# A change to a kernel

A Trainium2 kernel in Tile for eight cores. Each change is traced through the code before it is run; then its result is given, and at the end why.

## The reference

~~~python
import numpy as np
import jax
import jax.numpy as jnp
def _softmax(x, axis=-1):
    return jax.nn.softmax(x, axis=axis)
def _gelu(x):
    return jax.nn.gelu(x, approximate=True)
def _silu(x):
    return jax.nn.silu(x)
def _sigmoid(x):
    return jax.nn.sigmoid(x)
def _layernorm(x, axis=-1, eps=1e-05):
    m = jnp.mean(x, axis=axis, keepdims=True)
    v = jnp.var(x, axis=axis, keepdims=True)
    return (x - m) / jnp.sqrt(v + eps)
def _scatter_add(tgt, idx, src, axis=0):
    return tgt.at[idx].add(src)
def _segment_sum(src, seg, n):
    return jax.ops.segment_sum(src, seg, n)
kernel_name = 'mk_flamingo_gated_d1_seqx_r8_ebb956'
def setup_float32(seed: int=0):
    np.random.seed(seed)
    _w = jnp.asarray
    def _rec_inputs():
        import jax
        import jax.numpy as jnp
        _rk = jax.random.key(0)
        x = -0.0002928 + 1 * jax.random.normal(jax.random.fold_in(_rk, 1), (32, 100, 128), jnp.float32)
        _lenS = 100 - jax.random.randint(jax.random.fold_in(_rk, 7), (32,), 0, max(1, 100 // 4) + 1, jnp.int32)
        _lenS2 = 1444 - jax.random.randint(jax.random.fold_in(_rk, 8), (32,), 0, max(1, 1444 // 4) + 1, jnp.int32)
        _ctx_1024P = jax.random.normal(jax.random.fold_in(_rk, 11), (32, 16, 128), jnp.float32)
        _ctx_1024c = jax.random.dirichlet(jax.random.fold_in(_rk, 511), 0.3 * jnp.ones((16,), jnp.float32), (32, 1444))
        _ctx_1024t = jnp.einsum('bsk,bkd->bsd', _ctx_1024c, _ctx_1024P)
        _ctx_1024t = _ctx_1024t * jax.lax.rsqrt(jnp.mean(jnp.square(_ctx_1024t)) + 1e-12) * 0.953939
        ctx_1024 = -0.000292821 + 1.00034 * (_ctx_1024t + 0.3 * jax.random.normal(jax.random.fold_in(_rk, 611), (32, 1444, 128), jnp.float32))
        _g = jax.random.normal(jax.random.fold_in(_rk, 9001), (2, 1), jnp.float32)
        _g = jnp.sign(_g) * jnp.maximum(jnp.abs(_g), 1.0) + (_g == 0) * 1.0
        g_xattn = _g[0]
        g_ffn = _g[1]
        return (x, ctx_1024, g_xattn, g_ffn)
    x, ctx_1024, g_xattn, g_ffn = _rec_inputs()
    def _L0_xattn_setup():
        import jax, jax.numpy as jnp
        import numpy as np
        HIDDEN = 128
        HEADS = 16
        HEAD_DIM = HIDDEN // HEADS
        SCALE = 1.0 / np.sqrt(HEAD_DIM).astype(np.float32)
        key = jax.random.key(0)
        ks = jax.random.split(key, 8)
        b, t = (2, 256)
        x = jax.random.normal(ks[0], (b, t, HIDDEN), dtype=jnp.float32)
        context = x
        s = 0.02
        Wq = jax.random.normal(ks[1], (HIDDEN, HIDDEN), dtype=jnp.float32) * s
        Wk = jax.random.normal(ks[2], (HIDDEN, HIDDEN), dtype=jnp.float32) * s
        Wv = jax.random.normal(ks[3], (HIDDEN, HIDDEN), dtype=jnp.float32) * s
        Wo = jax.random.normal(ks[4], (HIDDEN, HIDDEN), dtype=jnp.float32) * s
        bo = jnp.zeros((HIDDEN,), dtype=jnp.float32)
        return {'x': x, 'context': context, 'Wq': Wq, 'Wk': Wk, 'Wv': Wv, 'Wo': Wo, 'bo': bo}
    _L0_xattn_all = _L0_xattn_setup()
    _L0_xattn_in = {k: v for k, v in _L0_xattn_all.items() if k in ('Wq', 'Wk', 'Wv', 'Wo', 'bo')}
    del _L0_xattn_all
    def _L0_ffn_setup():
        import jax, jax.numpy as jnp
        import numpy as np
        HIDDEN = 128
        NUM_EXPERTS = 8
        TOP_K = 2
        key = jax.random.key(0)
        k_x, k_r, k_w1, k_w2 = jax.random.split(key, 4)
        x = jax.random.normal(k_x, (4, 256, HIDDEN), dtype=jnp.float32)
        router_w = jax.random.normal(k_r, (NUM_EXPERTS, HIDDEN), dtype=jnp.float32) * HIDDEN ** (-0.5)
        w1 = jax.random.normal(k_w1, (NUM_EXPERTS, HIDDEN, 2 * HIDDEN), dtype=jnp.float32) * HIDDEN ** (-0.5)
        w2 = jax.random.normal(k_w2, (NUM_EXPERTS, 2 * HIDDEN, HIDDEN), dtype=jnp.float32) * (2 * HIDDEN) ** (-0.5)
        return {'x': x, 'router_w': router_w, 'w1': w1, 'w2': w2}
    _L0_ffn_all = _L0_ffn_setup()
    _L0_ffn_in = {k: v for k, v in _L0_ffn_all.items() if k in ('router_w', 'w1', 'w2')}
    del _L0_ffn_all
    return {'x': x, 'ctx_1024': ctx_1024, 'g_xattn': g_xattn, 'g_ffn': g_ffn, 'L0_xattn_Wq': _L0_xattn_in['Wq'], 'L0_xattn_Wk': _L0_xattn_in['Wk'], 'L0_xattn_Wv': _L0_xattn_in['Wv'], 'L0_xattn_Wo': _L0_xattn_in['Wo'], 'L0_xattn_bo': _L0_xattn_in['bo'], 'L0_ffn_router_w': _L0_ffn_in['router_w'], 'L0_ffn_w1': _L0_ffn_in['w1'], 'L0_ffn_w2': _L0_ffn_in['w2']}
def reference_float32(x, ctx_1024, g_xattn, g_ffn, L0_xattn_Wq, L0_xattn_Wk, L0_xattn_Wv, L0_xattn_Wo, L0_xattn_bo, L0_ffn_router_w, L0_ffn_w1, L0_ffn_w2):
    import jax
    import jax.numpy as jnp
    def _L0_xattn_ref(x, context, Wq, Wk, Wv, Wo, bo):
        import jax, jax.numpy as jnp
        import numpy as np
        HIDDEN = 128
        HEADS = 16
        HEAD_DIM = HIDDEN // HEADS
        SCALE = 1.0 / np.sqrt(HEAD_DIM).astype(np.float32)
        b, t, c = x.shape
        kv_t = context.shape[1]
        q = x @ Wq.T
        k = context @ Wk.T
        v = context @ Wv.T
        q = q.reshape(b, t, HEADS, HEAD_DIM).transpose(0, 2, 1, 3)
        k = k.reshape(b, kv_t, HEADS, HEAD_DIM).transpose(0, 2, 1, 3)
        v = v.reshape(b, kv_t, HEADS, HEAD_DIM).transpose(0, 2, 1, 3)
        scores = jnp.einsum('bhqd,bhkd->bhqk', q, k) * SCALE
        causal = jnp.tril(jnp.ones((t, kv_t), dtype=bool))
        scores = jnp.where(causal[None, None, :, :], scores, -jnp.inf)
        probs = jax.nn.softmax(scores, axis=-1)
        y = jnp.einsum('bhqk,bhkd->bhqd', probs, v)
        y = y.transpose(0, 2, 1, 3).reshape(b, t, c)
        return y @ Wo.T + bo
    def _L0_ffn_ref(x, router_w, w1, w2):
        import jax, jax.numpy as jnp
        import numpy as np
        HIDDEN = 128
        NUM_EXPERTS = 8
        TOP_K = 2
        bsz, seq, hidden = x.shape
        tokens = x.reshape(-1, hidden)
        logits = tokens @ router_w.T
        topk_vals, topk_idx = jax.lax.top_k(logits, TOP_K)
        weights = jax.nn.softmax(topk_vals, axis=-1)
        h = jnp.einsum('td,edf->etf', tokens, w1)
        h = jax.nn.gelu(h, approximate=False)
        out_all = jnp.einsum('etf,efd->etd', h, w2)
        out_ted = jnp.transpose(out_all, (1, 0, 2))
        gathered = jnp.take_along_axis(out_ted, topk_idx[:, :, None], axis=1)
        output = jnp.sum(weights[:, :, None] * gathered, axis=1)
        return output.reshape(bsz, seq, hidden)
    x = x + jnp.tanh(g_xattn[0]) * _L0_xattn_ref(_layernorm(x, axis=-1), ctx_1024, L0_xattn_Wq, L0_xattn_Wk, L0_xattn_Wv, L0_xattn_Wo, L0_xattn_bo)
    x = x + jnp.tanh(g_ffn[0]) * _L0_ffn_ref(_layernorm(x, axis=-1), L0_ffn_router_w, L0_ffn_w1, L0_ffn_w2)
    return x
_drawn_inputs = setup_float32
def setup_float32(seed=0):
    import zlib
    import numpy as np
    out = dict(_drawn_inputs(seed))
    spreads = {'L0_xattn_bo': (0.0, 0.1)}
    factors = {'L0_xattn_Wq': 8.0, 'L0_xattn_Wk': 8.0}
    for name, (base, spread) in spreads.items():
        noise = np.random.default_rng([zlib.crc32(name.encode()), seed]).standard_normal(out[name].shape)
        drawn = base * np.exp(spread * noise) if base else spread * noise
        out[name] = jnp.asarray(drawn.astype(out[name].dtype))
    for name, factor in factors.items():
        out[name] = (out[name] * factor).astype(out[name].dtype)
    return out
def setup_inputs():
    return {k: jnp.asarray(v).astype(jnp.bfloat16) for k, v in setup_float32(0).items()}
def reference(**inputs):
    out = reference_float32(**{k: v.astype(jnp.float32) for k, v in inputs.items()})
    return jax.tree.map(lambda v: v.astype(jnp.bfloat16), out)
~~~

## The kernel

This version passes the check below.

~~~python
import numpy as np
from concourse import bass, mybir
F32 = mybir.dt.float32
BF = mybir.dt.bfloat16
ALU = mybir.AluOpType
ACT = mybir.ActivationFunctionType
ENG = mybir.EngineType
CORES = ("core_a", "core_b", "hbm")
NB, T, D, E = 4, 100, 128, 8
NK = 448
def input_shard_spec():
    return {"x": (CORES, None, None), "ctx_1024": (CORES, None, None)}
def kernel(tc, ins, outs):
    nc = tc.nc
    x, ctx, out = ins["x"], ins["ctx_1024"], outs[0]
    SCALE = float(1.0 / np.sqrt(np.float32(8)))
    uid = [0]
    with (
        tc.sbuf_pool(name="sb", bufs=1) as sb,
        tc.psum_pool(name="ps", bufs=1) as ps,
        tc.manual_schedule(engines={ENG.PE, ENG.Activation, ENG.DVE, ENG.Pool, ENG.SP}),
    ):
        def bank(k, shape, dt=F32, nb=1):
            uid[0] += 1
            n = int(np.prod(shape[1:]))
            t = ps.tile(
                [128, nb * (512 if dt == F32 else 1024)], dt, offset=2048 * k, name=f"b{k}_{uid[0]}"
            )
            v = t[0 : shape[0], 0:n]
            if len(shape) == 3:
                v = v.rearrange("p (a b) -> p a b", a=shape[1])
            elif len(shape) == 4:
                v = v.rearrange("p (a b c) -> p a b c", a=shape[1], b=shape[2])
            return v
        def S(shape, dt, nm):
            return sb.tile(shape, dt, name=nm)
        xt = S([T, 2, 2, D], BF, "xt")
        nc.sync.dma_start(
            out=xt[:].rearrange("p h j d -> p h (j d)"),
            in_=x.rearrange("b t d -> (b t d)").rearrange("(h p f) -> p h f", h=2, p=T),
        )
        ct = S([T, 4, D], BF, "ct")
        nc.scalar.dma_start(
            out=ct[:].rearrange("q r d -> q (r d)"),
            in_=ctx[:, 0:T, :].rearrange("b (p r) d -> b p (r d)", r=4),
        )
        wa = {n: S([D, D], BF, "wa" + n) for n in ["Wk", "Wq", "Wv", "Wo"]}
        nc.sync.dma_start(out=wa["Wk"][:], in_=ins["L0_xattn_Wk"][:, :])
        nc.sync.dma_start(out=wa["Wq"][:], in_=ins["L0_xattn_Wq"][:, :])
        nc.scalar.dma_start(out=wa["Wv"][:], in_=ins["L0_xattn_Wv"][:, :])
        gs = S([T, 2], BF, "gs")
        nc.sync.dma_start(out=gs[:, 0:1], in_=ins["g_xattn"][:].partition_broadcast(T))
        nc.sync.dma_start(out=gs[:, 1:2], in_=ins["g_ffn"][:].partition_broadcast(T))
        bo = S([T, D], BF, "bo")
        nc.sync.dma_start(out=bo[:], in_=ins["L0_xattn_bo"][:].partition_broadcast(T))
        rw = S([E, D], BF, "rw")
        nc.sync.dma_start(out=rw[:], in_=ins["L0_ffn_router_w"][:, :])
        nc.sync.dma_start(out=wa["Wo"][:], in_=ins["L0_xattn_Wo"][:, :])
        w1s = S([D, E, 256], BF, "w1s")
        nc.sync.dma_start(out=w1s[:], in_=ins["L0_ffn_w1"].rearrange("e d f -> d e f"))
        w2s = S([128, E, 2, D], BF, "w2s")
        nc.sync.dma_start(
            out=w2s[:].rearrange("p e c d -> p e (c d)"),
            in_=ins["L0_ffn_w2"].rearrange("e (p c) d -> p e (c d)", c=2),
        )
        warm_in = S([128, 512], BF, "warm_in")
        nc.vector.memset(warm_in[:], 0.0)
        def warm(n, k, cols=512):
            w = bank(k, [128, cols])
            for _ in range(n):
                nc.tensor.matmul(w, warm_in[:, 0:128], warm_in[:, 0:cols], start=True, stop=True)
        scr = S([1, 2], F32, "scr")
        nc.vector.memset(scr[:], 0.0)
        nc.scalar.activation(scr[:, 1:2], scr[:, 0:1], ACT.Exp)
        identb = S([128, 128], BF, "identb")
        nc.gpsimd.memset(identb[:], 1.0)
        nc.gpsimd.affine_select(
            identb[:], identb[:], pattern=[[-1, 128]], compare_op=ALU.is_equal, fill=0.0, base=0, channel_multiplier=1
        )
        tri = S([128, 64], BF, "tri")
        nc.vector.memset(tri[:], 1.0)
        for hh in range(2):
            tv = tri[64 * hh : 64 * hh + 64, :]
            nc.gpsimd.affine_select(
                tv, tv, pattern=[[1, 64]], compare_op=ALU.is_ge, fill=0.0, base=0, channel_multiplier=-1
            )
        ntri = S([128, 36], BF, "ntri")
        nc.vector.memset(ntri[:], 0.0)
        for hh in range(2):
            tv = ntri[64 * hh : 64 * hh + 64, :]
            nc.gpsimd.affine_select(
                tv, tv, pattern=[[1, 36]], compare_op=ALU.is_ge, fill=-1e30, base=0, channel_multiplier=-1
            )
        hm3 = S([128, 4, 4], F32, "hm3")
        nc.vector.memset(hm3[:], 1.0)
        nc.gpsimd.affine_select(
            hm3[:], hm3[:], pattern=[[-32, 4], [-8, 4]], compare_op=ALU.is_ge, fill=0.0, base=0, channel_multiplier=1
        )
        nc.gpsimd.affine_select(
            hm3[:], hm3[:], pattern=[[32, 4], [8, 4]], compare_op=ALU.is_ge, fill=0.0, base=7, channel_multiplier=-1
        )
        sts = S([T, 4, 2, 9], F32, "sts")
        nc.vector.memset(sts[:], 0.0)
        nc.vector.memset(sts[:, :, :, 8:9], 128.0 * 1e-5)
        mhalf = S([T, 1], F32, "mhalf")
        nc.vector.memset(mhalf[:], -0.5)
        identf = S([128, 128], F32, "identf")
        nc.vector.tensor_copy(identf[:], identb[:])
        hm = S([128, 4], F32, "hm")
        nc.vector.tensor_reduce(
            hm[:], hm3[:].rearrange("p g j -> p j g"), axis=mybir.AxisListType.X, op=ALU.max
        )
        ctT = S([D, NK], BF, "ctT")
        nc.vector.memset(ctT[:, 400:NK], 0.0)
        vx = S([128, 4, 16, 9], BF, "vx")
        nc.vector.memset(vx[:, :, :, 8:9], 1.0)
        pA = [[S([128, 828], BF, f"pA{h}{g}") for g in range(2)] for h in range(2)]
        pB = [[S([128, 288], BF, f"pB{h}{g}") for g in range(2)] for h in range(2)]
        for h in range(2):
            for g in range(2):
                nc.vector.memset(pA[h][g][:, 800:828], 0.0)
        hTs = [S([128, 2, 428], BF, f"hT{i}") for i in range(3)]
        for i in range(3):
            nc.vector.memset(hTs[i][:, :, 400:428], 0.0)
        def ln_apply(dst, src, mv, rs):
            for j in range(2):
                nc.vector.tensor_scalar(
                    dst[:, j, :], src[:, j, :], mv[:, j, 0:1], rs[:, j : j + 1], ALU.subtract, ALU.mult
                )
        def ln_bn(src, i):
            for j in range(2):
                nc.vector.bn_stats(sts[:, i, j, 0:6], src[:, j, :])
        def ln_agg(i):
            mv = S([T, 2, 2], F32, f"mv{i}")
            for j in range(2):
                nc.vector.bn_aggr(mv[:, j, :], sts[:, i, j, :])
            return mv
        def ln_pow(mv, i):
            rs = S([T, 2], F32, f"rs{i}")
            nc.gpsimd.tensor_tensor(rs[:], mv[:, :, 1], mhalf[:].to_broadcast([T, 2]), ALU.pow)
            return mv, rs
        xc = [S([T, 2, D], BF, f"xc{h}") for h in range(2)]
        def ln_center(h, src, mv):
            for j in range(2):
                nc.vector.tensor_scalar(xc[h][:, j, :], src[:, j, :], mv[:, j, 0:1], None, ALU.subtract)
        def ln_scale(h, dst, rs):
            for j in range(2):
                nc.vector.tensor_scalar(dst[:, j, :], xc[h][:, j, :], rs[:, j : j + 1], None, ALU.mult)
        def wtrans(n, k, eng):
            p = bank(k, [128, D], BF)
            nc.tensor.transpose(p, wa[n][:], identb[:])
            w = S([128, D], BF, n + "T")
            eng(w[:], p)
            return w[:]
        qx = [S([128, 2, 4, T], BF, f"qx{h}") for h in range(2)]
        xn = [S([T, 2, D], BF, f"xn{h}") for h in range(2)]
        def query_T(h, copy):
            px = bank(6, [128, 2, T], BF)
            for j in range(2):
                nc.tensor.transpose(px[:, j, :], xn[h][:, j, :], identb[0:T, 0:T])
            xnT = S([128, 2 * T], BF, f"xnT{h}")
            copy(xnT[:].rearrange("p (t j) -> p j t", j=2), px)
            return xnT
        def q_mm(xnT, k):
            psq = bank(k, [128, 2, T])
            nc.tensor.matmul(psq.rearrange("p b t -> p (b t)"), WqT, xnT[:], start=True, stop=True)
            return psq
        warm(6, 7)
        pst = bank(0, [128, 4, T], BF)
        for r in range(4):
            nc.tensor.transpose(pst[:, r, :], ct[:, r, :], identb[0:T, 0:T])
        nc.scalar.copy(
            ctT[:, 0:400].rearrange("p (b q r) -> p r b q", b=4, r=4), pst.rearrange("p r (b q) -> p r b q", b=4)
        )
        ln_bn(xt[:, 0, :, :], 0)
        ln10 = ln_pow(ln_agg(0), 0)
        ln_bn(xt[:, 1, :, :], 1)
        mv1 = ln_agg(1)
        WkT = wtrans("Wk", 1, nc.vector.tensor_copy)
        ln11 = ln_pow(mv1, 1)
        selg = S([E, 4, 128], BF, "selg")
        nc.gpsimd.memset(selg[:], 1.0)
        nc.gpsimd.affine_select(
            selg[:], selg[:], pattern=[[-1, 4], [0, 128]], compare_op=ALU.is_equal, fill=0.0, base=-4,
            channel_multiplier=1,
        )
        WqT = wtrans("Wq", 2, nc.scalar.copy)
        psk = bank(4, [128, NK])
        nc.tensor.matmul(psk, WkT, ctT[:], start=True, stop=True)
        kT = S([128, NK], BF, "kT")
        nc.scalar.copy(kT[:], psk)
        ln_apply(xn[0], xt[:, 0, :, :], *ln10)
        xnT0 = query_T(0, nc.vector.tensor_copy)
        WvT = wtrans("Wv", 3, nc.scalar.copy)
        ln_apply(xn[1], xt[:, 1, :, :], *ln11)
        rst = S([E, 6], F32, "rst")
        rmv = S([E, 2], F32, "rmv")
        rwc = S([E, D], F32, "rwc")
        rwT = S([D, E], F32, "rwT")
        phg = S([T, 1], F32, "phg")
        warm(1, 7)
        q0a = q_mm(xnT0, 7)
        q0b = q_mm(xnT0, 2)
        psv = bank(5, [128, 2, 2, D])
        for hf in range(2):
            for ab in range(2):
                for bi in range(2):
                    k0 = (2 * hf + bi) * T + 64 * ab
                    nc.tensor.matmul(
                        psv[64 * bi : 64 * bi + 64, hf, ab, :], ctT[:, k0 : k0 + 64], WvT, start=True, stop=True
                    )
        for i in range(2):
            nc.vector.tensor_scalar(qx[0][:, :, i, :], q0a, hm[:, i : i + 1], None, ALU.mult)
        for i in range(2, 4):
            nc.scalar.mul(qx[0][:, :, i, :], q0b, hm[:, i : i + 1])
        xnT1 = query_T(1, nc.vector.tensor_copy)
        nc.vector.bn_stats(rst[:], rw[:])
        tg = S([T, 2], F32, "tg")
        nc.scalar.activation(tg[:], gs[:], ACT.Tanh)
        nc.scalar.copy(vx[:, :, :, 0:8], psv.rearrange("p h a (n d) -> p (h a) n d", d=8))
        def stile(k):
            uid[0] += 1
            return ps.tile([128, 2, 512], F32, offset=2048 * k, name=f"s{uid[0]}")
        def scores(h, gp, which, k):
            s = stile(k)
            for gi in range(2):
                g = 2 * gp + gi
                r = slice(32 * g, 32 * g + 32)
                if which == 1:
                    nc.tensor.matmul(
                        s[:, gi, 0:144].rearrange("p (j t) -> p j t", j=4), identb[:],
                        ntri[:].unsqueeze(1).to_broadcast([128, 4, 36]), start=True, stop=False,
                    )
            for gi in range(2):
                g = 2 * gp + gi
                r = slice(32 * g, 32 * g + 32)
                for bi in range(2):
                    k0 = (2 * h + bi) * T
                    o = slice(64 * bi, 64 * bi + 64)
                    if which == 0:
                        nc.tensor.matmul(
                            s[o, gi, 0:400], kT[r, k0 : k0 + 64],
                            qx[h][r, bi, :, :].rearrange("p j t -> p (j t)"), start=True, stop=True,
                        )
                    else:
                        nc.tensor.matmul(
                            s[o, gi, 0:144], kT[r, k0 + 64 : k0 + 128], qx[h][r, bi, :, 64:T],
                            start=False, stop=True,
                        )
            return s
        def expo(h, gp, which, s):
            n = 400 if which == 0 else 144
            p = (pA if which == 0 else pB)[h][gp]
            nc.scalar.activation(
                p[:, 0 : 2 * n].rearrange("p (g f) -> p g f", g=2), s[:, :, 0:n], ACT.Exp, scale=SCALE
            )
        def mask(h, gp):
            v = pA[h][gp][:, 0:800].rearrange("p (g t) -> p g t", g=8)[:, :, 0:64]
            nc.vector.tensor_tensor(v, v, tri[:].unsqueeze(1).to_broadcast([128, 8, 64]), ALU.mult)
        def pv(h, gp, ab, y):
            for hh in range(8):
                hd = gp * 8 + hh
                for bi in range(2):
                    if ab == 0:
                        rr = slice(64 * bi, 64 * bi + 64)
                        nc.tensor.matmul(
                            y[:, bi, 9 * hd : 9 * hd + 9], pA[h][gp][rr, hh * T : hh * T + 128],
                            vx[rr, 2 * h, hd, :], start=(hd == 0), stop=False,
                        )
                    else:
                        rr = slice(64 * bi, 64 * bi + 36)
                        nc.tensor.matmul(
                            y[64:T, bi, 9 * hd : 9 * hd + 9], pB[h][gp][rr, hh * 36 : hh * 36 + 36],
                            vx[rr, 2 * h + 1, hd, :], start=False, stop=False,
                        )
        def pv_close(h, y):
            for bi in range(2):
                rr = slice(64 * bi, 64 * bi + 64)
                nc.tensor.matmul(
                    y[:, bi, 144:153], pA[h][0][rr, 0:128], vx[rr, 2 * h, 0, :], start=False, stop=True
                )
        rD = S([T, 2, 2, 16], F32, "rD")
        yn = [S([T, 2, D], BF, f"yn{h}") for h in range(2)]
        yT = [S([128, T, 2], BF, f"yT{h}") for h in range(2)]
        x1 = [S([T, 2, D], F32, f"x1{h}") for h in range(2)]
        x2 = [S([T, 2, D], BF, f"x2{h}") for h in range(2)]
        x2T = [S([128, 2, T], BF, f"x2T{h}") for h in range(2)]
        x1F = [S([128, 2, T], F32, f"x1F{h}") for h in range(2)]
        yv = lambda p: p[0:T, :, 0:144].rearrange("p b (h n) -> p b h n", n=9)
        def norm_a(h, pyf):
            nc.vector.reciprocal(rD[:, h, :, :], yv(pyf)[:, :, :, 8])
        def norm_b(h, pyf):
            nc.vector.tensor_tensor(
                yn[h][:].rearrange("p b (n d) -> p b n d", d=8), yv(pyf)[:, :, :, 0:8],
                rD[:, h, :, :].unsqueeze(3).to_broadcast([T, 2, 16, 8]), ALU.mult,
            )
        def y_T(h, k, copy):
            p = bank(k, [128, 2, T], BF)
            for bi in range(2):
                nc.tensor.transpose(p[:, bi, :], yn[h][:, bi, :], identb[0:T, 0:T])
            copy(yT[h][:].rearrange("p t j -> p (t j)"), p.rearrange("p b t -> p (b t)"))
        def wo(h, k):
            p = bank(k, [T, 2, D])
            for j in range(2):
                nc.tensor.matmul(p[:, j, :], yT[h][:, :, j], WoT, start=True, stop=True)
            return p
        def resid(h, p):
            nc.vector.scalar_tensor_tensor(x1[h][:], p, tg[:, 0:1], xb[:, h, :, :], ALU.mult, ALU.add)
        def x1_T(h, k, copy):
            p = bank(k, [128, 2, T])
            for j in range(2):
                nc.tensor.transpose(p[:, j, :], x1[h][:, j, :], identf[0:T, 0:T])
            copy(x1F[h][:], p)
        def x2_T(h, k, copy):
            p = bank(k, [128, 2, T], BF)
            for j in range(2):
                nc.tensor.transpose(p[:, j, :], x2[h][:, j, :], identb[0:T, 0:T])
            copy(x2T[h][:], p)
        rt = [dict(
            m8=S([T, 2, 8], F32, f"m8{h}"), dl=S([T, 2], F32, f"dl{h}"),
            th=S([T, 2], F32, f"th{h}"), s=S([T, 2, E], F32, f"s{h}"), q=S([T, 2, E], F32, f"q{h}"),
        ) for h in range(2)]
        bc = lambda ap: ap.to_broadcast([T, 2, E])
        def logits(h, k):
            lg = bank(k, [T, 2, E])
            for j in range(2):
                nc.tensor.matmul(lg[:, j, :], x1F[h][:, j, :], rwT[:], start=True, stop=True)
            return lg
        def router_a(h, lg, rs):
            r = rt[h]
            for j in range(2):
                nc.vector.max(r["m8"][:, j, :], lg[:, j, :])
            for j in range(2):
                nc.vector.tensor_scalar(
                    r["dl"][:, j : j + 1], r["m8"][:, j, 0:1], r["m8"][:, j, 1:2], rs[:, j : j + 1],
                    ALU.subtract, ALU.mult,
                )
        def router_q(h, lg):
            r = rt[h]
            nc.vector.tensor_tensor(r["s"][:], lg, bc(r["m8"][:, :, 1:2]), ALU.is_ge)
            nc.vector.tensor_tensor(r["q"][:], lg, bc(r["m8"][:, :, 0:1]), ALU.is_equal)
            nc.vector.scalar_tensor_tensor(r["q"][:], r["q"][:], 2.0, r["s"][:], ALU.mult, ALU.subtract)
        def router_pool(h, lg, rs):
            r = rt[h]
            tt = nc.gpsimd.tensor_tensor
            for j in range(2):
                nc.vector.max(r["m8"][:, j, :], lg[:, j, :])
            tt(r["dl"][:], r["m8"][:, :, 0], r["m8"][:, :, 1], ALU.subtract)
            tt(r["dl"][:], r["dl"][:], rs[:], ALU.mult)
            nc.vector.tensor_tensor(r["s"][:], lg, bc(r["m8"][:, :, 1:2]), ALU.is_ge)
            nc.vector.tensor_tensor(r["q"][:], lg, bc(r["m8"][:, :, 0:1]), ALU.is_equal)
            tt(r["q"][:], r["q"][:], r["q"][:], ALU.add)
            tt(r["q"][:], r["q"][:], r["s"][:], ALU.subtract)
        def router_pool2(h):
            r = rt[h]
            tt = nc.gpsimd.tensor_tensor
            tt(r["q"][:], r["q"][:], bc(r["th"][:].unsqueeze(2)), ALU.mult)
            tt(wg[h][:], r["q"][:], r["s"][:], ALU.add)
        def router_b(h):
            r = rt[h]
            nc.scalar.activation(r["th"][:], r["dl"][:], ACT.Tanh, scale=0.5)
        wg = [S([T, 2, E], F32, f"wg{h}") for h in range(2)]
        def router_c(h):
            r = rt[h]
            for j in range(2):
                nc.vector.scalar_tensor_tensor(
                    wg[h][:, j, :], r["q"][:, j, :], r["th"][:, j : j + 1], r["s"][:, j, :], ALU.mult, ALU.add
                )
        wgT = S([E, 2 * T], BF, "wgT")
        gb = S([128, 4, 200], BF, "gb")
        def gate_T(k, copy):
            p = bank(k, [E, 2, T])
            for j in range(2):
                nc.tensor.transpose(p[:, j, :], wg[1][:, j, :], identf[0:T, 0:T])
            copy(wgT[:], p.rearrange("p j t -> p (j t)"))
        def gate_bc(i, k, copy):
            p = bank(k, [128, 2, 200])
            for e in range(2):
                nc.tensor.matmul(p[:, e, :], selg[:, 2 * i + e, :], wgT[:], start=True, stop=True)
            copy(gb[:, 2 * i : 2 * i + 2, :], p)
        def mm1(h, ep):
            p = stile(2 * (ep % 2))
            for ei in range(2):
                for c in range(2):
                    nc.tensor.matmul(
                        p[:, ei, c * 200 : c * 200 + 200],
                        w1s[:, 2 * ep + ei, :].rearrange("p (f c) -> p c f", c=2)[:, c, :],
                        x2T[h][:].rearrange("p j t -> p (j t)"),
                        start=True, stop=True,
                    )
            return p
        def gelu(u, p):
            nc.scalar.activation(hTs[u % 3][:, :, 0:400], p[:, :, 0:400], ACT.Gelu)
        def gate(u, i, n):
            v = hTs[u % 3][:, i % 2 : i % 2 + n, 0:400].rearrange("p e (c t) -> p e c t", c=2)
            g = gb[:, i : i + n, :].unsqueeze(2).to_broadcast([128, n, 2, 200])
            nc.vector.tensor_tensor(v, v, g, ALU.mult)
        def mm2g(u, pa, i):
            h, ep = units[u]
            for c in range(2):
                for j in range(2):
                    o = c * 200 + j * T
                    nc.tensor.matmul(
                        pa[:, j, :], hTs[u % 3][:, i, o : o + 128], w2s[:, 2 * ep + i, c, :],
                        start=False, stop=(u == 7 and i == 1 and c == 1 and j == 1),
                    )
        def mm2(u):
            h, ep = units[u]
            p = bank(4 + u % 2, [128, 2, 2, D])
            for ei in range(2):
                for j in range(2):
                    for c in range(2):
                        o = c * 200 + j * T
                        nc.tensor.matmul(
                            p[:, ei, j, :], hTs[u % 3][:, ei, o : o + 128], w2s[:, 2 * ep + ei, c, :],
                            start=(c == 0), stop=(c == 1),
                        )
            return p
        prod = [S([T, 2, 2, D], BF, f"prod{i}") for i in range(3)]
        ob = [S([T, 256], BF, f"ob{h}") for h in range(2)]
        def comb(u, p):
            h, ep = units[u]
            w = wg[h][:, :, 2 * ep : 2 * ep + 2].rearrange("p j e -> p e j").unsqueeze(3)
            nc.vector.tensor_tensor(prod[u % 3][:], p[0:T], w.to_broadcast([T, 2, 2, D]), ALU.mult)
        def acc(u, pa):
            for ei in range(2):
                nc.tensor.matmul(
                    pa.rearrange("p j d -> p (j d)"), identb[0:T, :],
                    prod[u % 3][:, ei, :, :].rearrange("p j d -> p (j d)"),
                    start=(u % 4 == 0 and ei == 0), stop=(u == 3 and ei == 1),
                )
        def final(h, pa):
            nc.vector.scalar_tensor_tensor(
                ob[h][:].rearrange("p (j d) -> p j d", j=2), pa[0:T], phg[:], x1[h][:], ALU.mult, ALU.add
            )
        every = S([T, 2, 8, 256], BF, "every")
        def send(h):
            ev = every[:, h, :, :]
            with tc.collective(replica_groups=[list(range(8))], shared_outs=[ev], sems=1) as cc:
                (recv,) = cc.sems
                inc = cc.remote_dma_broadcast_einops(ev, ob[h][:], remote_sem=recv, repeat="R p f -> S p R f")
                cc.wait_inc(recv, inc, acquire=[ev])
            dst = out.rearrange("b t d -> (b t d)").rearrange("(r h p f) -> h p r f", r=8, h=2, p=T)
            nc.sync.dma_start(out=dst[h], in_=ev)
        warm(2, 3)
        a00 = scores(0, 0, 0, 0)
        expo(0, 0, 0, a00)
        a01 = scores(0, 1, 0, 2)
        expo(0, 1, 0, a01)
        q1 = q_mm(xnT1, 7)
        qs1 = S([128, 2, T], BF, "qs1")
        nc.vector.tensor_copy(qs1[:], q1)
        b00 = scores(0, 0, 1, 4)
        expo(0, 0, 1, b00)
        for i in range(4):
            nc.vector.tensor_scalar(qx[1][:, :, i, :], qs1[:], hm[:, i : i + 1], None, ALU.mult)
        warm(2, 6)
        b01 = scores(0, 1, 1, 0)
        expo(0, 1, 1, b01)
        pwo = bank(6, [128, D], BF)
        nc.tensor.transpose(pwo, wa["Wo"][:], identb[:])
        mask(0, 0)
        WoTt = S([128, D], BF, "WoT")
        WoT = WoTt[:]
        nc.vector.tensor_copy(WoT, pwo)
        mask(0, 1)
        bt = S([T, D], F32, "bt")
        xb = S([T, 2, 2, D], F32, "xb")
        nc.gpsimd.tensor_scalar(bt[:], bo[:], tg[:, 0:1], None, ALU.mult)
        nc.gpsimd.tensor_tensor(
            xb[:].rearrange("p h j d -> p (h j) d"), bt[:].unsqueeze(1).to_broadcast([T, 4, D]),
            xt[:].rearrange("p h j d -> p (h j) d"), ALU.add,
        )
        a10 = scores(1, 0, 0, 2)
        expo(1, 0, 0, a10)
        a11 = scores(1, 1, 0, 4)
        expo(1, 1, 0, a11)
        y0 = stile(6)
        pv(0, 0, 0, y0)
        pv(0, 1, 0, y0)
        pv(0, 0, 1, y0)
        pv(0, 1, 1, y0)
        pv_close(0, y0)
        b10 = scores(1, 0, 1, 0)
        expo(1, 0, 1, b10)
        b11 = scores(1, 1, 1, 2)
        expo(1, 1, 1, b11)
        nc.vector.bn_aggr(rmv[:], rst[:])
        nc.vector.tensor_scalar(phg[:], tg[:, 1:2], 0.5, None, ALU.mult)
        nc.vector.tensor_scalar(rwc[:], rw[:], rmv[:, 0:1], None, ALU.subtract)
        mask(1, 0)
        norm_a(0, y0)
        norm_b(0, y0)
        mask(1, 1)
        y_T(0, 7, nc.vector.tensor_copy)
        nc.scalar.activation(scr[:, 1:2], scr[:, 0:1], ACT.Gelu)
        y1 = stile(4)
        pv(1, 0, 0, y1)
        psr = bank(6, [128, E])
        nc.tensor.transpose(psr, rwc[:], identf[0:E, 0:E])
        nc.vector.tensor_copy(rwT[:], psr)
        o0 = wo(0, 0)
        resid(0, o0)
        pv(1, 1, 0, y1)
        pv(1, 0, 1, y1)
        x1_T(0, 7, nc.scalar.copy)
        pv(1, 1, 1, y1)
        pv_close(1, y1)
        ln_bn(x1[0], 2)
        mv20 = ln_agg(2)
        mv20, rs20 = ln_pow(mv20, 2)
        nm20 = S([T, 2], F32, "nm20")
        nc.vector.tensor_scalar(nm20[:], mv20[:, :, 0], -1.0, None, ALU.mult)
        for j in range(2):
            nc.scalar.activation(xc[0][:, j, :], x1[0][:, j, :], ACT.Identity, bias=nm20[:, j : j + 1])
        norm_a(1, y1)
        norm_b(1, y1)
        lg0 = logits(0, 3)
        y_T(1, 1, nc.scalar.copy)
        ln_scale(0, x2[0], rs20)
        x2_T(0, 6, nc.scalar.copy)
        o1 = wo(1, 5)
        router_a(0, lg0, rs20)
        router_b(0)
        router_q(0, lg0)
        units = [(h, ep) for h in range(2) for ep in range(4)]
        pH = {}
        pH[0] = mm1(*units[0])
        gelu(0, pH[0])
        resid(1, o1)
        router_c(0)
        pH[1] = mm1(*units[1])
        gelu(1, pH[1])
        ln_bn(x1[1], 3)
        mv21 = ln_agg(3)
        mv21, rs21 = ln_pow(mv21, 3)
        x1_T(1, 7, nc.vector.tensor_copy)
        pa = [ps.tile([128, 2, D], F32, offset=2048 * (6 + h), name=f"pa{h}")[:] for h in range(2)]
        pW = {}
        pH[2] = mm1(*units[2])
        gelu(2, pH[2])
        pW[0] = mm2(0)
        ln_apply(x2[1], x1[1], mv21, rs21)
        comb(0, pW[0])
        pH[3] = mm1(*units[3])
        lg1 = logits(1, 6)
        lgs = S([T, 2, E], F32, "lgs")
        nc.scalar.copy(lgs[:], lg1)
        gelu(3, pH[3])
        x2_T(1, 7, nc.scalar.copy)
        router_pool(1, lgs, rs21)
        pW[1] = mm2(1)
        comb(1, pW[1])
        pH[4] = mm1(*units[4])
        gelu(4, pH[4])
        router_b(1)
        router_pool2(1)
        acc(0, pa[0])
        pW[2] = mm2(2)
        comb(2, pW[2])
        pH[5] = mm1(*units[5])
        gelu(5, pH[5])
        acc(1, pa[0])
        gate_T(7, nc.scalar.copy)
        pW[3] = mm2(3)
        comb(3, pW[3])
        pH[6] = mm1(*units[6])
        gate_bc(0, 7, nc.scalar.copy)
        gelu(6, pH[6])
        acc(2, pa[0])
        pW[4] = mm2(4)
        comb(4, pW[4])
        acc(3, pa[0])
        final(0, pa[0])
        send(0)
        pH[7] = mm1(*units[7])
        g7 = lambda i: nc.scalar.activation(hTs[1][:, i, 0:400], pH[7][:, i, 0:400], ACT.Gelu)
        gate_bc(1, 7, nc.scalar.copy)
        g7(0)
        g7(1)
        pW[5] = mm2(5)
        gate(6, 0, 2)
        comb(5, pW[5])
        acc(4, pa[1])
        for i in range(2):
            mm2g(6, pa[1], i)
        gate(7, 2, 1)
        mm2g(7, pa[1], 0)
        acc(5, pa[1])
        gate(7, 3, 1)
        mm2g(7, pa[1], 1)
        final(1, pa[1])
        send(1)
~~~

## The check

Each version is built for the chip and then run in the instruction-level simulator with its race detector on. The run must end, and the outputs must be finite and agree with the reference within bounds. A version can fail by a data race, a semaphore race, a deadlock, NaN or inf, wrong values, a read of memory that it has not written, or a refusal by the build. The simulator fills memory that was never written with NaN and refuses most reads of bytes that still belong to an earlier tile. Tile gives a tile its slot at its first write; tiles of one tag take their slots in the order in which the code first writes them, while other ready work may be reordered; a deadlock over slots is found when the kernel is built.

## Change 1, to the kernel above

~~~diff
--- before.py
+++ after.py
@@ -119,8 +119,8 @@
         for h in range(2):
             for g in range(2):
                 nc.vector.memset(pA[h][g][:, 800:828], 0.0)
-        hTs = [S([128, 2, 428], BF, f"hT{i}") for i in range(3)]
-        for i in range(3):
+        hTs = [S([128, 2, 428], BF, f"hT{i}") for i in range(5)]
+        for i in range(5):
             nc.vector.memset(hTs[i][:, :, 400:428], 0.0)
         def ln_apply(dst, src, mv, rs):
             for j in range(2):
@@ -390,9 +390,9 @@
                     )
             return p
         def gelu(u, p):
-            nc.scalar.activation(hTs[u % 3][:, :, 0:400], p[:, :, 0:400], ACT.Gelu)
+            nc.scalar.activation(hTs[u % 5][:, :, 0:400], p[:, :, 0:400], ACT.Gelu)
         def gate(u, i, n):
-            v = hTs[u % 3][:, i % 2 : i % 2 + n, 0:400].rearrange("p e (c t) -> p e c t", c=2)
+            v = hTs[u % 5][:, i % 2 : i % 2 + n, 0:400].rearrange("p e (c t) -> p e c t", c=2)
             g = gb[:, i : i + n, :].unsqueeze(2).to_broadcast([128, n, 2, 200])
             nc.vector.tensor_tensor(v, v, g, ALU.mult)
         def mm2g(u, pa, i):
@@ -401,7 +401,7 @@
                 for j in range(2):
                     o = c * 200 + j * T
                     nc.tensor.matmul(
-                        pa[:, j, :], hTs[u % 3][:, i, o : o + 128], w2s[:, 2 * ep + i, c, :],
+                        pa[:, j, :], hTs[u % 5][:, i, o : o + 128], w2s[:, 2 * ep + i, c, :],
                         start=False, stop=(u == 7 and i == 1 and c == 1 and j == 1),
                     )
         def mm2(u):
@@ -412,7 +412,7 @@
                     for c in range(2):
                         o = c * 200 + j * T
                         nc.tensor.matmul(
-                            p[:, ei, j, :], hTs[u % 3][:, ei, o : o + 128], w2s[:, 2 * ep + ei, c, :],
+                            p[:, ei, j, :], hTs[u % 5][:, ei, o : o + 128], w2s[:, 2 * ep + ei, c, :],
                             start=(c == 0), stop=(c == 1),
                         )
             return p
@@ -539,48 +539,48 @@
         pW = {}
         pH[2] = mm1(*units[2])
         gelu(2, pH[2])
+        ln_apply(x2[1], x1[1], mv21, rs21)
+        pH[3] = mm1(*units[3])
+        gelu(3, pH[3])
         pW[0] = mm2(0)
-        ln_apply(x2[1], x1[1], mv21, rs21)
+        x2_T(1, 7, nc.vector.tensor_copy)
         comb(0, pW[0])
-        pH[3] = mm1(*units[3])
         lg1 = logits(1, 6)
         lgs = S([T, 2, E], F32, "lgs")
         nc.scalar.copy(lgs[:], lg1)
-        gelu(3, pH[3])
-        x2_T(1, 7, nc.scalar.copy)
+        pH[4] = mm1(*units[4])
+        gelu(4, pH[4])
         router_pool(1, lgs, rs21)
+        router_b(1)
+        router_pool2(1)
         pW[1] = mm2(1)
         comb(1, pW[1])
-        pH[4] = mm1(*units[4])
-        gelu(4, pH[4])
-        router_b(1)
-        router_pool2(1)
+        pH[5] = mm1(*units[5])
+        gelu(5, pH[5])
         acc(0, pa[0])
+        pH[6] = mm1(*units[6])
+        gelu(6, pH[6])
         pW[2] = mm2(2)
         comb(2, pW[2])
-        pH[5] = mm1(*units[5])
-        gelu(5, pH[5])
-        acc(1, pa[0])
         gate_T(7, nc.scalar.copy)
+        pH[7] = mm1(*units[7])
+        gelu(7, pH[7])
         pW[3] = mm2(3)
         comb(3, pW[3])
-        pH[6] = mm1(*units[6])
         gate_bc(0, 7, nc.scalar.copy)
-        gelu(6, pH[6])
-        acc(2, pa[0])
+        acc(1, pa[0])
         pW[4] = mm2(4)
         comb(4, pW[4])
+        acc(2, pa[0])
         acc(3, pa[0])
         final(0, pa[0])
         send(0)
-        pH[7] = mm1(*units[7])
-        g7 = lambda i: nc.scalar.activation(hTs[1][:, i, 0:400], pH[7][:, i, 0:400], ACT.Gelu)
         gate_bc(1, 7, nc.scalar.copy)
-        g7(0)
-        g7(1)
         pW[5] = mm2(5)
+        for ei in range(2):
+            for j in range(2):
+                nc.scalar.mul(prod[2][:, ei, j, :], pW[5][0:T, ei, j, :], wg[1][:, j, 2 + ei : 3 + ei])
         gate(6, 0, 2)
-        comb(5, pW[5])
         acc(4, pa[1])
         for i in range(2):
             mm2g(6, pa[1], i)
~~~

### Trace

1. Hunks in order.
 - Hunk 1: `hTs` grows from 3 to 5 SBUF tiles of [128, 2, 428] bf16, and the tail memset loop grows with it.
 - Hunks 2 to 4: `gelu`, `gate`, `mm2g` and `mm2` index `hTs[u % 5]`.
 - Hunk 5: `ln_apply(x2[1], ...)`, `mm1` and `gelu` of units 3 to 7 move earlier. `x2_T(1, 7)` copies on DVE instead of ACT. `router_b(1)` and `router_pool2(1)` move up; `acc(1)` and `acc(2)` move down. `g7` goes away. `comb(5, ...)` becomes four `nc.scalar.mul` into `prod[2]`. Banks 0-3 (`mm1`), 4/5 (`mm2`), 6 (`lg1`, `pa[0]`) and 7 (transposes, gates, `pa[1]`) are touched.

2. Do all five `hTs` tiles have written tails? `nc.vector.memset(hTs[i][:, :, 400:428], 0.0)` runs for i in 0..4. The largest `mm2` slice starts at o = 200 + 100 = 300 and ends at 428, so it uses 28 tail columns; `gelu` writes 0:400 and leaves the tail alone. Every byte read is written. Growth is 2 × 1712 = 3424 bytes per partition. The large tiles (`every` 8192, `w1s` and `w2s` 4096 each, four `pA` of 1656) are far below the 208 KiB the Trainium skill leaves usable.

3. Does the modulus agree everywhere? Units 0..7 map to 0, 1, 2, 3, 4, 0, 1, 2. Writers of columns 0:400 are `gelu(0..7)` and, in place, `gate(6)` and `gate(7)`. Readers are `mm2(0..5)` on slots 0, 1, 2, 3, 4, 0, then `gate(6)`/`mm2g(6)` on slot 1 and `gate(7)`/`mm2g(7)` on slot 2. The old `g7` wrote a literal `hTs[1]`, which would now be wrong, but the diff deletes it and `gelu(7, pH[7])` writes `hTs[2]`. No literal index remains.

4. Is any slot overwritten before its reader? `gelu(5)` rewrites slot 0 and `pW[0] = mm2(0)` stands earlier. `gelu(6)` rewrites slot 1, with `pW[1] = mm2(1)` earlier. `gelu(7)` rewrites slot 2, with `pW[2] = mm2(2)` just after `gelu(6, pH[6])` and before `pH[7]`. Every write-after-read edge points backward in program order. These are Tile tiles, so the semaphore from PE to ACT is generated from the access history.

5. Are the PSUM slots of `mm1` free in time? `stile(2 * (ep % 2))` gives banks 0/1 to units 0, 2, 4, 6 and banks 2/3 to units 1, 3, 5, 7. Before `mm1` of unit 3 comes `gelu(1)`; of unit 4, `gelu(2)`; of unit 5, `gelu(3)`; of unit 6, `gelu(4)`; of unit 7, `gelu(5)`. The last reader of each older tile precedes the new tile's first write, so neither a stale tile nor a backward wait appears. `lg0` in bank 3 has its last read in `router_q(0, lg0)`, before `pH[1]`.

6. Is `x2T[1]` ready for unit 4, the first unit with h = 1? `ln_apply(x2[1], x1[1], mv21, rs21)` needs `rs21`, issued by `ln_pow(mv21, 3)` above it. Then `x2_T(1, 7, nc.vector.tensor_copy)` transposes and copies, and `pH[4] = mm1(*units[4])` follows. Unit 3 uses `x2T[0]`. Bank 7 held `x1_T(1, 7)`, copied out by DVE earlier. The new copy reads bf16 from PSUM to SBUF on VectorE; the Trainium skill's PSUM page allows VectorE reads of any dtype. Legal and ordered.

7. Bank 6: the `pa[0]` tile is made before `lg1 = logits(1, 6)`, but its first write is `acc(0, pa[0])`. `nc.scalar.copy(lgs[:], lg1)`, the only reader of `lg1`, still precedes `acc(0)`. `x1F[1]` for `logits` came from `x1_T(1, 7)` above. The older tile on the bank, from `x2_T(0, 6)`, was copied long before. Order holds.

8. Bank 7 sequence: `x2_T(1)`, `gate_T`, `gate_bc(0)`, `gate_bc(1)`, then `acc(4, pa[1])`. Each is copied out before the next write, and `pa[1]` is first written after `gate_bc(1, 7, nc.scalar.copy)`. `gate_T` needs `wg[1]`: `router_b(1)` and `router_pool2(1)` now follow `router_pool(1, lgs, rs21)` directly, ahead of `gate_T`. The Pool operands are SBUF (`rt[1]`, `rs21`, `wg[1]`), not PSUM.

9. Banks 4/5: `mm2(u)` uses 4 + u % 2. `pW[2]` follows `comb(0)`, `pW[3]` follows `comb(1)`, `pW[4]` follows `comb(2)`, and `pW[5]` follows `comb(3)`. At entry, bank 5 had `o1`, read by `resid(1, o1)`, and banks 4/5 had `y1`, read by `norm_b(1, y1)`. Each group's c = 0 and c = 1 matmuls are adjacent in the c loop, so a later start clearing the bank's bits finds the earlier groups finished.

10. `prod[u % 3]`, with the accumulations moved: `comb(3)` writes `prod[0]` after `acc(0)`. `comb(4)` writes `prod[1]`, and `acc(1, pa[0])` now stands just before `pW[4] = mm2(4)`, hence before it. The new muls write `prod[2]` after `acc(2, pa[0])`, and `acc(3)` reads `prod[0]` from `comb(3)`. `acc(4)` reads `prod[1]` and `acc(5)` reads `prod[2]`. A suspicion that `comb(4)` destroys unit 1's product closes on that `acc(1)` line.

11. Is the replacement of `comb(5)` the same arithmetic? Unit 5 is (h = 1, ep = 1), experts 2 and 3. `wg[1][:, j, 2 + ei : 3 + ei]` picks expert 2 + ei for sub-token j as a [T, 1] fp32 operand; `pW[5][0:T, ei, j, :]` and `prod[2][:, ei, j, :]` are both [100, 128]. Loops cover all four blocks. ScalarE may read PSUM and take a per-partition scale from SBUF, as the Trainium skill states for ACTIVATE, and the output is bf16 in SBUF. `wg[1]` was finished by Pool, so the ACT read has a tracked producer. Equal values.

12. Accumulation flags: `acc(0)` alone starts `pa[0]`, and units 0, 1, 2, 3 still accumulate in order, with no other bank 6 write between. `pa[1]` starts at `acc(4)`, after all gate tiles on bank 7, so no later start clears it. `mm2g(6)`, `mm2g(7, ..., 0)`, `acc(5)` and `mm2g(7, ..., 1)` are unchanged in order and columns. `gate(6, 0, 2)` scales `hTs[1]` after `gelu(6)`; `gate(7, 2, 1)` and `gate(7, 3, 1)` scale rows 0 and 1 of `hTs[2]` after `gelu(7)`.

13. Could the queues lock? All dependencies examined point from a later line to an earlier one, across PE, ACT, DVE and Pool, so in-order queues cannot form a cycle from them. `send(0)` still follows `final(0, pa[0])`, which follows `acc(3)`; the two sends keep their order, separate `every` halves and own `sems=1`. Moving `mm1(7)` and `gelu(7)` ahead of `send(0)` leaves its semaphore untouched.

14. Weighing: no fault was found. The riskiest new accesses are the early `gelu(7)` into `hTs[2]`, closed by `pW[2] = mm2(2)` standing before it, and the `prod[1]` and `prod[2]` reuse, closed by `acc(1)` and `acc(2)`. The remaining doubt is the four ScalarE muls, whose shapes and memories check out. The forecast is a pass.

Verdict before the run: it passes the check (chance of passing: 91 in 100).

### Result

The version passed the check.

## Why change 1 passed

A near version gave wrong values:

~~~text
AssertionError: relative error 2.639199e-01 > 2e-2
assert 0.26391987311507176 < 0.02
~~~

From that version to this one:

~~~diff
--- before.py
+++ after.py
@@ -120,6 +120,6 @@
             for g in range(2):
                 nc.vector.memset(pA[h][g][:, 800:828], 0.0)
-        hTs = [S([128, 2, 428], BF, f"hT{i}") for i in range(4)]
-        for i in range(4):
+        hTs = [S([128, 2, 428], BF, f"hT{i}") for i in range(5)]
+        for i in range(5):
             nc.vector.memset(hTs[i][:, :, 400:428], 0.0)
         def ln_apply(dst, src, mv, rs):
@@ -391,7 +391,7 @@
             return p
         def gelu(u, p):
-            nc.scalar.activation(hTs[u % 4][:, :, 0:400], p[:, :, 0:400], ACT.Gelu)
+            nc.scalar.activation(hTs[u % 5][:, :, 0:400], p[:, :, 0:400], ACT.Gelu)
         def gate(u, i, n):
-            v = hTs[u % 4][:, i % 2 : i % 2 + n, 0:400].rearrange("p e (c t) -> p e c t", c=2)
+            v = hTs[u % 5][:, i % 2 : i % 2 + n, 0:400].rearrange("p e (c t) -> p e c t", c=2)
             g = gb[:, i : i + n, :].unsqueeze(2).to_broadcast([128, n, 2, 200])
             nc.vector.tensor_tensor(v, v, g, ALU.mult)
@@ -402,5 +402,5 @@
                     o = c * 200 + j * T
                     nc.tensor.matmul(
-                        pa[:, j, :], hTs[u % 4][:, i, o : o + 128], w2s[:, 2 * ep + i, c, :],
+                        pa[:, j, :], hTs[u % 5][:, i, o : o + 128], w2s[:, 2 * ep + i, c, :],
                         start=False, stop=(u == 7 and i == 1 and c == 1 and j == 1),
                     )
@@ -413,5 +413,5 @@
                         o = c * 200 + j * T
                         nc.tensor.matmul(
-                            p[:, ei, j, :], hTs[u % 4][:, ei, o : o + 128], w2s[:, 2 * ep + ei, c, :],
+                            p[:, ei, j, :], hTs[u % 5][:, ei, o : o + 128], w2s[:, 2 * ep + ei, c, :],
                             start=(c == 0), stop=(c == 1),
                         )
~~~

The riskiest place is reuse of the `hTs` tiles, because `gelu` now runs further ahead of `mm2`. A slot may be rewritten only after the `mm2` that consumes it has been written, since Tile orders accesses as the code lists them and keeps whichever value came last. That rule comes from the code's order and Tile's dependency tracking.

With `u % 5`, `gelu(5)` takes slot 0 after `mm2(0)`, `gelu(6)` takes slot 1 after `mm2(1)`, and `gelu(7)` takes slot 2 after `pW[2] = mm2(2)`. All earlier values are used first.

The near version differs only in four slots and `u % 4`. There `gelu(6, pH[6])` writes slot 2 just before `pW[2] = mm2(2)`, and `gelu(7, pH[7])` writes slot 3 just before `pW[3] = mm2(3)`. So units 2 and 3 (half 0, experts 4 to 7) multiply the hidden values of units 6 and 7 (half 1). Every access is ordered and every byte written, so the result is finite but wrong: the message gives relative error 2.639199e-01 against 2e-2. The message names no unit; this pair is read from the code.

In the original kernel three slots sufficed, because `gelu` led `mm2` less: `gelu(3, pH[3])` followed `pW[0] = mm2(0)`.

The trace in hindsight. The forecast was right. Step 4 decided it: it listed the slot rewrites by `gelu(5)`, `gelu(6)` and `gelu(7)` and found `mm2(0)`, `mm2(1)` and `mm2(2)` before them. Step 3 had fixed the slot map 0, 1, 2, 3, 4, 0, 1, 2, and a recount agrees. Step 14 named `gelu(7)` into `hTs[2]`; the near version's damage comes from that move and from `gelu(6)`. The remaining doubt in step 14, the four `nc.scalar.mul` writes into `prod[2]`, is settled by the pass for the simulator only; no run on a chip is shown.

To carry over. When a producer is moved further ahead of its consumer over a rotating set of tiles, list for each slot the next write and the last read in program order, and size the rotation so that the read stands first; ordered dependencies do not save a value that was overwritten too early.
